# A change to a kernel

A Trainium2 kernel in Tile for eight cores. Each change is traced through the code before it is run; then its result is given, and at the end why.

## The inputs

From the reference program:

~~~python
kernel_name = 'mk_decoder_postln_d1_seqx_r2_18be3a'
~~~

The reference program's inputs, by name, type and shape, before any split over the cores:

~~~text
x: bfloat16 [16, 256, 2048]
ctx_4096: bfloat16 [16, 256, 2048]
L0_ffn_W_base: bfloat16 [2048, 2048]
L0_ffn_gate_W: bfloat16 [8, 2048]
L0_ffn_A: bfloat16 [8, 8, 2048]
L0_ffn_B: bfloat16 [8, 2048, 8]
~~~

## The kernel

This version passes the check below.

~~~python
import contextlib
import ml_dtypes
import numpy as np
from concourse import bass, mybir
from concourse import replica_groups as rg
from concourse.libnrt import PhysicalAddress
BF = mybir.dt.bfloat16
F32 = mybir.dt.float32
U32 = mybir.dt.uint32
I32 = mybir.dt.int32
ACTF = mybir.ActivationFunctionType
ALU = mybir.AluOpType
AX = mybir.AxisListType
L = 2048
EPS = 1e-5
LN2 = 0.6931471805599453
NST = 3
RATIO = 0.0
LEAD = 1200.0
BLAGS = [0, 8, 1, 2, 3, 4, 5, 6, 7]
def input_shard_spec():
    ax = ("core_a", "core_b", "hbm")
    return {
        "x": (ax, None, None),
        "ctx_4096": (ax, None, None),
        "L0_ffn_W_base": (ax, None),
        "L0_ffn_B": (None, ax, None),
    }
def dft_tables():
    n1 = np.arange(128)
    d1 = np.zeros((128, 128))
    d1[:, 0] = 1.0
    d1[:, 1] = np.cos(np.pi * n1)
    for k in range(1, 64):
        d1[:, 2 * k] = np.cos(2 * np.pi * k * n1 / 128)
        d1[:, 2 * k + 1] = -np.sin(2 * np.pi * k * n1 / 128)
    fwd = np.zeros((16, 128, 128))
    inv = np.zeros((16, 128, 128))
    zw = np.zeros((16, 128, 72))
    gw8 = np.zeros((8, 128, 128))
    gw0 = np.zeros((8, 128, 128))
    for g in range(16):
        for j in range(4):
            s = 4 * g + j
            if s == 0:
                ent = [(0, 0), (1024, 0)]
                ent += [(128 * k2, t) for k2 in range(1, 8) for t in (0, 1)]
                ent += [(64 + 128 * k2, t) for k2 in range(8) for t in (0, 1)]
            else:
                ent = [(s + 128 * k2, t) for k2 in range(16) for t in (0, 1)]
            for m, (k, im) in enumerate(ent):
                o = 32 * j + m
                k1 = k % 128
                mult = 1.0 if k in (0, 1024) else 2.0
                real_slot = {0: 0, 64: 1}.get(k1)
                for n2 in range(16):
                    th = 2 * np.pi * k * n2 / L
                    c, sn = np.cos(th), np.sin(th)
                    if real_slot is not None:
                        fwd[g, n2 * 8 + real_slot, o] = -sn if im else c
                        inv[g, o, n2 * 8 + real_slot] = mult * (-sn if im else c) / L
                    else:
                        fwd[g, n2 * 8 + 2 * j, o] = -sn if im else c
                        fwd[g, n2 * 8 + 2 * j + 1, o] = c if im else sn
                        inv[g, o, n2 * 8 + 2 * j] = mult * (-sn if im else c) / L
                        inv[g, o, n2 * 8 + 2 * j + 1] = mult * (c if im else sn) / L
                for bi, b in enumerate(BLAGS):
                    th = 2 * np.pi * k * b / L
                    c, sn = np.cos(th), np.sin(th)
                    cb = 1.0
                    if real_slot is not None:
                        terms = [(real_slot, c, c)]
                    else:
                        terms = [(2 * j, c, c), (2 * j + 1, sn, sn)]
                    for q, zv, gv in terms:
                        if bi == 0:
                            zw[g, o, 64 + q] = mult * zv / L
                            gw0[g // 2, 64 * (g % 2) + 8 * (g // 2) + q, o] = cb * gv
                        else:
                            zw[g, o, (bi - 1) * 8 + q] = mult * zv / L
                            gw8[g // 2, 64 * (g % 2) + (bi - 1) * 8 + q, o] = cb * gv
    part = lambda t: np.ascontiguousarray(t.transpose(1, 0, 2)).reshape(128, -1)
    d1m = np.concatenate([d1[:64], d1[1:65]])
    d1m[127] *= 0.5
    tabs = [np.eye(128), np.concatenate([d1, d1m], axis=1), d1.T.copy(), part(fwd), part(zw), part(gw8), part(gw0), part(inv)]
    return [np.ascontiguousarray(t).astype(ml_dtypes.bfloat16) for t in tabs]
def route(arm, src, dst):
    base = arm.logical - arm.logical % 8
    ps = rg.logical_to_physical_core_id(base + src, arm.node_id_4)
    pd = rg.logical_to_physical_core_id(base + dst, arm.node_id_4)
    return PhysicalAddress.from_phys(pd, node_id=arm.node_id_4), rg.get_dma_mask_from_physical(ps, pd)
def kernel(tc, ins, outs):
    nc = tc.nc
    groups = [list(range(8))]
    x = ins["x"][:].flatten_outer_dims()
    ctx = ins["ctx_4096"][:].flatten_outer_dims()
    wb, gate, la, lb = (ins[k] for k in ("L0_ffn_W_base", "L0_ffn_gate_W", "L0_ffn_A", "L0_ffn_B"))
    outv = outs[0][:].flatten_outer_dims().rearrange("(r t p) d -> r t p d", r=8, t=4)
    tabs = dft_tables()
    tab_dram = [nc.inline_tensor(t, name=f"tab{i}") for i, t in enumerate(tabs)]
    load = {"a": 0.0, "v": 0.0}
    def charge(who, ns):
        load[who] += ns
    def cp(out, in_, n, bf=False):
        lead = load["a"] - load["v"]
        if lead > LEAD or (bf and lead > -LEAD):
            charge("v", n * (0.521 if bf else 1.042) + 65)
            nc.vector.tensor_copy(out, in_)
        else:
            charge("a", n * 0.833 + 60)
            nc.scalar.activation(out, in_, ACTF.Copy)
    def trace(gen):
        load.update(a=0.0, v=0.0)
        for _ in gen:
            pass
    stack = contextlib.ExitStack()
    with stack:
        pool = lambda **kw: stack.enter_context(tc.tile_pool(**kw))
        cpool = pool(name="const", bufs=1)
        k4 = pool(name="k4", bufs=2)
        small = pool(name="small", bufs=4)
        psf = [pool(name=f"ps{k}", bufs=2, space=bass.MemoryType.PSUM) for k in range(NST)]
        ppm = pool(name="ppm", bufs=8 - 2 * NST, space=bass.MemoryType.PSUM)
        fpool = pool(name="fft", bufs=1)
        region = [0, 38400, 19200]
        def t4(name):
            return k4.tile([128, L], BF, name=name, tag="r4")
        def bank(which, dtype=F32, name="bk"):
            return which.tile([128, 512 if dtype == F32 else 1024], dtype, name=name, tag="bk")
        def sm(name, n, dtype=F32):
            return small.tile([128, n], dtype, name=name, tag=name)
        consts = [cpool.tile([128, t.shape[1]], BF, name=f"c{i}") for i, t in enumerate(tabs)]
        ident, d1, i1, fwd, zw, gw8, gw0, inv = consts
        xr = [cpool.tile([128, L], BF, name=f"xr{t}") for t in range(4)]
        def ld(eng, out, in_):
            eng.dma_start(out=out, in_=in_)
        cload = lambda eng, i: ld(eng, consts[i][:], tab_dram[i][:])
        ld(nc.sync, xr[0][:], x[0:128, :])
        cload(nc.scalar, 0)
        cload(nc.sync, 1)
        ld(nc.scalar, xr[1][:], x[128:256, :])
        cload(nc.sync, 3)
        cload(nc.scalar, 4)
        ld(nc.sync, xr[2][:], x[256:384, :])
        cload(nc.sync, 2)
        wn = [t4("wn0"), t4("wn1")]
        bn = cpool.tile([128, 2, 128], BF, name="bn")
        for ot in range(2):
            ld(nc.sync, wn[ot][:], wb[ot * 128:(ot + 1) * 128, :])
            for c in range(2):
                ld(nc.sync, bn[:, ot, c * 64:c * 64 + 64].rearrange("o (e r) -> o e r", e=8), lb[:, ot * 128:(ot + 1) * 128, :].rearrange("e o r -> o e r"))
        for i in (5, 6):
            cload(nc.sync, i)
        cxs = {}
        def ctx_load(b):
            cx = cxs[b] = fpool.tile([128, 2, L], BF, name="cx", tag="cx", offset=3 * 19200)
            ld(nc.sync, cx[:], ctx[b * 256:(b + 1) * 256, :].rearrange("(i p) s -> p i s", p=128))
        ctx_load(0)
        cload(nc.sync, 7)
        ld(nc.sync, xr[3][:], x[384:512, :])
        ga = t4("ga")
        ld(nc.sync, ga[:64, :], la[:, :, :].rearrange("e r d -> (e r) d"))
        ld(nc.sync, ga[64:72, :], gate[:, :])
        half = cpool.tile([128, 1], F32, name="half")
        nc.gpsimd.memset(half[:], -0.5)
        iota8 = cpool.tile([128, 8], F32, name="iota8")
        nc.gpsimd.iota(iota8[:], pattern=[[1, 8]], base=0, channel_multiplier=0, allow_small_or_imprecise_dtypes=True)
        warm = sm("warm", 2)
        nc.vector.memset(warm[:, 0:1], 0.0)
        nc.scalar.activation(warm[:, 1:2], warm[:, 0:1], ACTF.Exp)
        def transposes(which, src_of, n, dst_of, rows=128):
            for i0 in range(0, n, 8):
                m = min(8, n - i0)
                ps = bank(which, BF)
                v = ps[:, :m * 128].rearrange("p (i r) -> p i r", i=m)[:, :, :rows]
                for i in range(m):
                    nc.tensor.transpose(v[:, i, :], src_of(i0 + i), ident[:rows, :rows])
                cp(dst_of(i0, i0 + m), v, m * rows, bf=True)
                yield "B" if i0 + 8 >= n else None
        wfull = cpool.tile([128, 8, 2, 16, 128], BF, name="wfull")
        bfull = cpool.tile([128, 8, 256], BF, name="bfull")
        gaT = cpool.tile([128, 16, 72], BF, name="gaT")
        ones = cpool.tile([128, 128], BF, name="ones")
        nc.gpsimd.memset(ones[:], 1.0)
        gsum = cpool.tile([128, 72], F32, name="gsum")
        def row_sums(pps, blocks, n, out):
            ps = bank(pps)
            f = sm("rsum", 4)
            for i in range(n):
                for k in range(16):
                    nc.tensor.matmul(ps[:, i:i + 1], blocks(i, k), ones[:, 0:1], start=(k == 0), stop=(k == 15))
            charge("a", 70)
            nc.scalar.activation(f[:, 0:n], ps[:, 0:n], ACTF.Copy)
            nc.gpsimd.tensor_copy(out[:, 0], f[:, 0:n])
            nc.gpsimd.tensor_copy(f[:, 2:2 + n], out[:, 0])
            nc.gpsimd.tensor_tensor(out[:, 1], f[:, 0:n], f[:, 2:2 + n], ALU.subtract)
        def w_stream():
            bmine = cpool.tile([128, 256], BF, name="bmine")
            wts = []
            f = sm("wmean", 4)
            for ot in range(2):
                nc.scalar.activation(wn[ot][:], wn[ot][:], ACTF.Copy, accum_out=f[:, ot:ot + 1])
                nc.gpsimd.tensor_scalar(f[:, 2 + ot:3 + ot], f[:, ot:ot + 1], 1.0 / L, None, ALU.mult)
                nc.vector.tensor_scalar(wn[ot][:], wn[ot][:], f[:, 2 + ot:3 + ot], None, ALU.subtract)
                charge("a", 1900)
                charge("v", 600)
            for ot in range(2):
                wt = cpool.tile([128, L], BF, name="wt", tag="x2T", bufs=3)
                wts.append(wt)
                wv = wt[:].rearrange("p (k o) -> p k o", k=16)
                yield from transposes(ppm, lambda k: wn[ot][:, k * 128:(k + 1) * 128], 16, lambda a, b: wv[:, a:b, :])
                yield
            yield "sums"
            for ot in range(2):
                ps = bank(ppm, BF)
                nc.tensor.transpose(ps[:, 0:128], bn[:, ot, :], ident[:])
                cp(bmine[:, ot * 128:(ot + 1) * 128], ps[:, 0:128], 128, bf=True)
                yield
            with tc.collective(replica_groups=groups, shared_outs=[wfull[:], bfull[:]], sems=3) as cc:
                inc = []
                for ot in range(2):
                    inc.append(cc.remote_dma_broadcast_einops(
                        wfull[:, :, ot].rearrange("p r k o -> p r (k o)"), wts[ot][:], remote_sem=cc.sems[ot], repeat="R p f -> S p R f"))
                inc.append(cc.remote_dma_broadcast_einops(bfull[:], bmine[:], remote_sem=cc.sems[2], repeat="R p f -> S p R f"))
                for i in range(3):
                    cc.wait_inc(cc.sems[i], inc[i], acquire=[bfull[:] if i == 2 else wfull[:, :, i]])
        def ga_stream():
            yield from transposes(ppm, lambda k: ga[:72, k * 128:(k + 1) * 128], 16, lambda a, b: gaT[:, a:b, :], rows=72)
            ps = bank(ppm)
            for k in range(16):
                nc.tensor.matmul(ps[:, 0:72], ones[:], gaT[:, k, :], start=(k == 0), stop=(k == 15))
            cp(gsum[:], ps[:, 0:72], 72)
        def square_sum(st, c, src):
            junk = small.tile([128, 512], BF, name="junk", tag="junk", bufs=2)
            out = junk[:]
            if len(src.shape) == 2:
                out = junk[:, 0:src.shape[1]]
            if len(src.shape) == 3:
                out = out.rearrange("p (n m) -> p n m", m=src.shape[2])
            charge("a", 512 * 0.833 + 160)
            nc.scalar.activation(out, src, ACTF.Square, accum_out=st[:, 1, c:c + 1])
        def stats(st, eps):
            r = small.tile([128, 12], F32, name="lnr", tag="lnr", bufs=8)
            nc.vector.reduce_sum(r[:, 0:2], st[:], axis=AX.X)
            g = nc.gpsimd
            g.tensor_scalar(r[:, 2:4], r[:, 0:2], 1.0 / L, None, ALU.mult)
            g.tensor_tensor(r[:, 4:5], r[:, 2:3], r[:, 2:3], ALU.mult)
            g.tensor_tensor(r[:, 5:6], r[:, 3:4], r[:, 4:5], ALU.subtract)
            g.tensor_scalar(r[:, 6:7], r[:, 5:6], 0.0, eps, ALU.max, ALU.add)
            g.tensor_scalar(r[:, 8:9], r[:, 2:3], -1.0, None, ALU.mult)
            g.tensor_tensor(r[:, 7:8], r[:, 6:7], half[:], ALU.pow)
            g.tensor_scalar(r[:, 11:12], r[:, 7:8], 0.0625, None, ALU.mult)
            g.tensor_tensor(r[:, 10:11], r[:, 6:7], r[:, 7:8], ALU.mult)
            g.tensor_scalar(r[:, 9:10], r[:, 6:7], EPS, None, ALU.mult)
            return r
        def last_stats(st, eps):
            r = sm("lns", 12)
            col = lambda i: r[:, i:i + 1]
            v = nc.vector
            v.reduce_sum(r[:, 0:2], st[:], axis=AX.X)
            v.tensor_scalar(col(2), col(0), 1.0 / L, None, ALU.mult)
            v.tensor_scalar(col(3), col(0), col(2), None, ALU.mult)
            v.tensor_scalar(col(4), col(1), col(3), 1.0 / L, ALU.subtract, ALU.mult)
            v.tensor_scalar(col(5), col(4), 0.0, eps, ALU.max, ALU.add)
            v.tensor_scalar(col(6).bitcast(I32), col(5).bitcast(I32), -0.5, float(0x5F1FFFF9), ALU.mult, ALU.add)
            v.tensor_scalar(col(8), col(5), -0.703952253, None, ALU.mult)
            v.tensor_scalar(col(9), col(5), -0.5, None, ALU.mult)
            for y, c, c0, out in ((6, 8, 1.68191391, 10), (10, 9, 1.5, 7)):
                v.scalar_tensor_tensor(col(11), col(y), col(y), col(c), ALU.mult, ALU.mult)
                v.scalar_tensor_tensor(col(out), col(11), c0, col(y), ALU.add, ALU.mult)
            charge("v", 1000)
            return r
        def normalize(r, ap, n=L):
            nc.vector.tensor_scalar(ap, ap, r[:, 2:3], r[:, 7:8], ALU.subtract, ALU.mult)
            charge("v", n * 0.26 + 65)
        lr1, lr2 = {}, {}
        def fft_stream(t):
            k = t % NST
            pps = psf[k]
            xt = xr[t]
            wide = lambda name, dtype=BF: fpool.tile([128, L], dtype, name=name, tag=f"w{k}", bufs=2, offset=region[k])
            nine = lambda name: fpool.tile([128, 9, 128], BF, name=name, tag=f"m{k}", bufs=3, offset=region[k] + 8192)
            F = fpool.tile([128, 16, 128], BF, name="F", tag=f"F{k}", offset=region[k] + 8192 + 6912)
            xT = wide("xT")
            xv = xt[:].rearrange("p (n m) -> p m n", m=16)
            tv = xT[:, 0:L].rearrange("p (i r) -> p i r", i=16)
            yield from transposes(pps, lambda j: xv[:, j, :], 16, lambda a, c: tv[:, a:c, :])
            S1 = wide("S1")
            sv = S1[:, 0:L].rearrange("p (g n q) -> p n g q", g=16, n=16)
            for h in range(4):
                ps = bank(pps)
                for j in range(4):
                    nc.tensor.matmul(ps[:, j * 128:(j + 1) * 128], tv[:, 4 * h + j, :], d1[:, 0:128], start=True, stop=True)
                cp(sv[:, 4 * h:4 * h + 4], ps[:].rearrange("p (n g q) -> p n g q", n=4, g=16), 512)
                yield "B" if h == 3 else None
            S2w = wide("S2")
            S2 = S2w[:, 0:L].rearrange("p (g r) -> p g r", g=16)
            yield from transposes(pps, lambda g: S1[:, g * 128:(g + 1) * 128], 16, lambda a, c: S2[:, a:c, :])
            sq = S2
            for h in range(4):
                ps = bank(pps)
                pv = ps[:].rearrange("p (g r) -> p g r", g=4)
                for j in range(4):
                    g = 4 * h + j
                    nc.tensor.matmul(pv[:, j, :], fwd[:, g * 128:(g + 1) * 128], S2[:, g, :], start=True, stop=True)
                gs = slice(4 * h, 4 * h + 4)
                nc.scalar.activation(F[:, gs, :], pv, ACTF.Copy)
                nc.vector.tensor_tensor(sq[:, gs, :], F[:, gs, :], F[:, gs, :], ALU.mult)
                charge("a", 490)
                charge("v", 335)
                yield "B" if h == 3 else None
            Zr = nine("Zr")
            for h in range(2):
                za = bank(pps)
                for j in range(8):
                    g = 8 * h + j
                    nc.tensor.matmul(za[:, j * 64:(j + 1) * 64], sq[:, g, :], zw[:, g * 72:g * 72 + 64], start=True, stop=True)
                cp(Zr[:, 1:9, h * 64:(h + 1) * 64].rearrange("p b (g q) -> p g b q", g=8), za[:].rearrange("p (g b q) -> p g b q", g=8, b=8), 512)
            zb = bank(pps)
            for g in range(16):
                nc.tensor.matmul(zb[:, g * 8:(g + 1) * 8], sq[:, g, :], zw[:, g * 72 + 64:g * 72 + 72], start=True, stop=True)
            cp(Zr[:, 0, :], zb[:, :128], 128)
            yield
            ZT = nine("ZT")
            yield from transposes(pps, lambda j: Zr[:, j, :], 9, lambda a, c: ZT[:, a:c, :])
            m8, v = sm("m8", 40), sm("v8", 8)
            nc.vector.reduce_sum(m8[:, 33:34], Zr[:, 0, :], axis=AX.X)
            C = []
            for p in range(2):
                ps = bank(pps)
                cols = [(2, 0, 128), (3, 0, 128), (4, 0, 128), (1, 0, 64), (0, 1, 65)] if p == 0 else [(j, 0, 128) for j in range(5, 9)]
                o = 0
                for j, c0, c1 in cols:
                    nc.tensor.matmul(ps[:, o:o + c1 - c0], ZT[:, j, :], i1[:, c0:c1], start=True, stop=True)
                    o += c1 - c0
                C.append(ps)
                nc.vector.max(m8[:, 8 * p:8 * p + 8], ps[:, 0:511 + p])
                yield
            nc.vector.tensor_copy(m8[:, 32:33], C[0][:, 511:512])
            nc.vector.tensor_copy(m8[:, 16:32], m8[:, 0:16])
            nc.vector.max(v[:], m8[:, 0:34])
            nv = sm("nv", 3)
            nc.vector.tensor_scalar(nv[:, 1:2], v[:, 0:1], -1.0, LN2, ALU.mult, ALU.add)
            nc.vector.tensor_scalar(nv[:, 2:3], v[:, 6:7], v[:, 7:8], 0.5, ALU.add, ALU.mult)
            nc.vector.tensor_scalar(nv[:, 0:1], v[:, 0:1], -1.0, None, ALU.mult)
            E, W = nine("E"), nine("W")
            Ef, Wf = (T[:].rearrange("p b a -> p (b a)") for T in (E, W))
            r = sm("rz", 8)
            for p in range(2):
                sl = slice(512 * p, 512 * p + 512)
                nc.scalar.activation(Ef[:, sl], C[p][:], ACTF.Exp, bias=nv[:, 1:2])
                nc.vector.scalar_tensor_tensor(Wf[:, sl], C[p][:], nv[:, 2:3], Ef[:, sl], ALU.is_ge, ALU.mult, accum_out=r[:, 4 + p:5 + p])
            nc.scalar.activation(r[:, 3:4], m8[:, 33:34], ACTF.Exp, bias=nv[:, 0:1])
            nc.vector.scalar_tensor_tensor(r[:, 6:7], m8[:, 33:34], nv[:, 2:3], r[:, 3:4], ALU.is_ge, ALU.mult)
            nc.vector.scalar_tensor_tensor(r[:, 7:8], Wf[:, 511:512], -0.5, r[:, 6:7], ALU.mult, ALU.add)
            nc.vector.tensor_scalar(r[:, 0:1], r[:, 4:5], r[:, 5:6], r[:, 7:8], ALU.add, ALU.add)
            nc.vector.tensor_tensor(r[:, 1:2], r[:, 0:1], r[:, 6:7], ALU.add)
            nc.vector.scalar_tensor_tensor(r[:, 2:3], r[:, 0:1], EPS, r[:, 0:1], ALU.mult, ALU.mult)
            charge("v", 3700)
            charge("a", 1024 * 0.833 + 200)
            yield
            wT = nine("wT")
            yield from transposes(pps, lambda j: W[:, j, :], 8, lambda a, c: wT[:, a:c, :])
            Vr = nine("Vr")
            vv = Vr[:, 1:9, :].rearrange("p h (g b q) -> p b (h g) q", g=2, b=8)
            d1m = d1[:, 128:256]
            for c in range(3):
                ps = bank(pps)
                if c == 2:
                    nc.tensor.matmul(ps[:, 0:128], wT[64:128, 3, :], d1m[64:128, :], start=True, stop=True)
                    cp(Vr[:, 0, :].rearrange("p (o h q) -> p h o q", o=2, h=8), ps[:, 0:128].rearrange("p (h o q) -> p h o q", h=8, o=2), 128)
                else:
                    for i in range(4):
                        o = ps[:, i * 128:(i + 1) * 128]
                        if c or i:
                            nc.tensor.matmul(o, wT[:, (i - 1, 4 + i)[c], :], d1[:, 0:128], start=True, stop=True)
                        else:
                            nc.tensor.matmul(o, wT[0:64, 3, :], d1m[0:64, :], start=True, stop=True)
                    cp(vv[:, 4 * c:4 * c + 4], ps[:].rearrange("p (b g q) -> p b g q", b=4, g=16), 512)
                yield None if c < 2 else "B"
            VT = nine("VT")
            yield from transposes(pps, lambda j: Vr[:, j, :], 9, lambda a, c: VT[:, a:c, :])
            Y = F
            Fv = F[:].rearrange("p (h o) r -> p h o r", o=2)
            for h in range(2):
                pv = [bank(pps)[:].rearrange("p (g r) -> p g r", g=4) for o in range(2)]
                for j in range(4):
                    for tab, blk in ((gw8, 1), (gw0, 0)):
                        for o in range(2):
                            m, rs = 4 * h + j, slice(64 * o, 64 * o + 64)
                            nc.tensor.matmul(pv[o][:, j, :], tab[rs, m * 128:(m + 1) * 128], VT[rs, blk * (1 + m), :], start=bool(blk), stop=not blk)
                for o in range(2):
                    fv = Fv[:, 4 * h:4 * h + 4, o, :]
                    nc.vector.tensor_tensor(fv, fv, pv[o], ALU.mult)
                    charge("v", 600)
                yield
            U = wide("U")
            uv = U[:, 0:L].rearrange("p (n g q) -> p g n q", g=16, n=16)
            for h in range(4):
                ps = bank(pps)
                for j in range(4):
                    g = 4 * h + j
                    nc.tensor.matmul(ps[:, j * 128:(j + 1) * 128], Y[:, g, :], inv[:, g * 128:(g + 1) * 128], start=True, stop=True)
                cp(uv[:, 4 * h:4 * h + 4], ps[:].rearrange("p (g n q) -> p g n q", g=4, n=16), 512)
                yield "B" if h == 3 else None
            UT = wide("UT")
            tv = UT[:, 0:L].rearrange("p (i r) -> p i r", i=16)
            yield from transposes(pps, lambda j: U[:, j * 128:(j + 1) * 128], 16, lambda a, c: tv[:, a:c, :])
            st = small.tile([128, 2, 4], F32, name="st", tag="st")
            for h in range(4):
                ps = bank(pps)
                for j in range(4):
                    nc.tensor.matmul(ps[:, j * 128:(j + 1) * 128], tv[:, 4 * h + j, :], i1[:], start=True, stop=True)
                yv = xt[:].rearrange("p (n m) -> p n m", m=16)[:, :, 4 * h:4 * h + 4]
                nc.vector.scalar_tensor_tensor(yv, yv, r[:, 1:2], ps[:].rearrange("p (m n) -> p n m", m=4), ALU.mult, ALU.add, accum_out=st[:, 0, h:h + 1])
                charge("v", 670)
                square_sum(st, h, yv)
                yield "v" if h == 3 else None
            lr1[t] = (st, r[:, 2:3])
            yield "B"
        cTs, csums = {}, {}
        def ctx_stream(b, pps):
            cT = cTs[b] = fpool.tile([128, 16, 256], BF, name="cT", tag="cT", offset=3 * 19200 + 8192)
            for i in range(2):
                yield from transposes(pps, lambda k: cxs[b][:, i, k * 128:(k + 1) * 128], 16, lambda a, c: cT[:, a:c, i * 128:(i + 1) * 128])
            cs = csums[b] = cpool.tile([128, 256], F32, name="csum", tag="csum")
            ps = bank(pps)
            hl = sm("hl", 4, BF)
            hf = sm("hf", 4)
            row_sums(pps, lambda i, k: cT[:, k, i * 128:(i + 1) * 128], 2, hl[:].rearrange("p (a i) -> p a i", i=2))
            nc.gpsimd.tensor_copy(hf[:], hl[:])
            for i in range(2):
                dg = small.tile([128, 2, 128], BF, name="dg", tag="dg", bufs=1)
                for j in range(2):
                    charge("a", 170)
                    nc.scalar.activation(dg[:, j, :], ident[:], ACTF.Copy, scale=hf[:, 2 * j + i:2 * j + i + 1])
                    nc.tensor.matmul(ps[:, i * 128:(i + 1) * 128], ones[:], dg[:, j, :], start=(j == 0), stop=(j == 1))
            cp(cs[:], ps[:, 0:256], 256)
            yield
        def attn_stream(b):
            pps = (ppm, psf[1])[b]
            x1 = xr[2 * b:2 * b + 2]
            cx, cT = cxs[b], cTs[b]
            P = []
            for i in range(2):
                x1T = t4("x1T")
                tv = x1T[:].rearrange("p (i r) -> p i r", i=16)
                yield from transposes(pps, lambda k: x1[i][:, k * 128:(k + 1) * 128], 16, lambda a, c: tv[:, a:c, :])
                ps = bank(pps)
                st, eps = lr1[2 * b + i]
                lr1[2 * b + i] = stats(st, eps)
                for k in range(16):
                    nc.tensor.matmul(ps[:, 0:256], x1T[:, k * 128:(k + 1) * 128], cT[:, k, :], start=(k == 0), stop=(k == 15))
                mx, r = sm("mx", 4), lr1[2 * b + i]
                sim = small.tile([128, 256], F32, name="sim", tag="sim", bufs=2)
                nc.vector.scalar_tensor_tensor(sim[:], csums[b][:], r[:, 8:9], ps[:, 0:256], ALU.mult, ALU.add)
                nc.vector.reduce_max(mx[:, 0:1], sim[:], axis=AX.X)
                nc.vector.tensor_scalar(mx[:, 1:2], mx[:, 0:1], r[:, 11:12], -1.0, ALU.mult, ALU.mult)
                charge("v", 860)
                Pe = sim
                nc.scalar.activation(Pe[:], sim[:], ACTF.Exp, bias=mx[:, 1:2], scale=r[:, 11:12], accum_out=mx[:, 2:3])
                charge("a", 420)
                yield
                nc.vector.reciprocal(mx[:, 3:4], mx[:, 2:3])
                Pb = small.tile([128, 256], BF, name="Pb", tag="Pb", bufs=2)
                nc.vector.tensor_scalar(Pb[:], Pe[:], mx[:, 3:4], None, ALU.mult)
                charge("v", 400)
                P.append(Pb)
                yield "B"
            for i in range(2):
                z = x1[i]
                st = small.tile([128, 2, 4], F32, name="st", tag="st")
                for h in range(4):
                    ps = bank(pps)
                    sl = slice(h * 512, (h + 1) * 512)
                    for j in range(2):
                        nc.tensor.matmul(ps[:], P[j][:, i * 128:(i + 1) * 128], cx[:, j, sl], start=(j == 0), stop=(j == 1))
                    nc.vector.scalar_tensor_tensor(z[:, sl], ps[:], lr1[2 * b + i][:, 10:11], z[:, sl], ALU.mult, ALU.add, accum_out=st[:, 0, h:h + 1])
                    charge("v", 670)
                    square_sum(st, h, z[:, sl])
                    yield "v" if h == 3 else None
                lr2[2 * b + i] = stats(st, lr1[2 * b + i][:, 9:10])
                yield
        ffn_state = {}
        def ffn_gate(t, pps):
            x2 = xr[t]
            x2T = cpool.tile([128, L], BF, name="x2T", tag="x2T", bufs=3)
            tv = x2T[:].rearrange("p (i r) -> p i r", i=16)
            yield from transposes(pps, lambda k: x2[:, k * 128:(k + 1) * 128], 16, lambda a, c: tv[:, a:c, :])
            hT = small.tile([128, 128], BF, name="hT", tag="hT", bufs=3)
            st = small.tile([128, 2, 5 if t == 3 else 4], F32, name="fst", tag="fst3" if t == 3 else "fst", bufs=1 if t == 3 else 3)
            ffn_state[t] = (x2T, hT, st)
            lg = bank(pps)
            for k in range(16):
                nc.tensor.matmul(lg[:, 0:72], x2T[:, k * 128:(k + 1) * 128], gaT[:, k, :], start=(k == 0), stop=(k == 15))
            ls = sm("ls", 72)
            r = lr2[t]
            nc.vector.scalar_tensor_tensor(ls[:], gsum[:], r[:, 8:9], lg[:, 0:72], ALU.mult, ALU.add)
            charge("v", 150)
            yield "v"
            m8, fx, wd = sm("g8", 8), sm("gf", 8), sm("wd", 16)
            ix = sm("gi", 8, U32)
            nc.vector.max(m8[:], ls[:, 64:72])
            nc.vector.max_index(ix[:], m8[:], ls[:, 64:72])
            nc.vector.tensor_copy(fx[:, 0:2], ix[:, 0:2])
            nc.vector.tensor_scalar(fx[:, 2:3], m8[:, 1:2], m8[:, 0:1], None, ALU.subtract)
            nc.scalar.activation(fx[:, 3:4], fx[:, 2:3], ACTF.Exp, scale=r[:, 7:8])
            nc.vector.tensor_scalar(fx[:, 4:5], fx[:, 3:4], 0.5, 0.5, ALU.mult, ALU.add)
            nc.vector.reciprocal(fx[:, 5:6], fx[:, 4:5])
            nc.vector.tensor_tensor(fx[:, 6:7], fx[:, 5:6], fx[:, 3:4], ALU.mult)
            nc.vector.tensor_scalar(wd[:, 0:8], iota8[:], fx[:, 0:1], fx[:, 5:6], ALU.is_equal, ALU.mult)
            nc.vector.tensor_scalar(wd[:, 8:16], iota8[:], fx[:, 1:2], fx[:, 6:7], ALU.is_equal, ALU.mult)
            nc.vector.tensor_tensor(wd[:, 0:8], wd[:, 0:8], wd[:, 8:16], ALU.add)
            hw = small.tile([128, 128], BF, name="hw", tag="hw", bufs=2)
            nc.vector.tensor_tensor(
                hw[:, 0:64].rearrange("p (e r) -> p e r", e=8),
                ls[:, 0:64].rearrange("p (e r) -> p e r", e=8),
                wd[:, 0:8].rearrange("p (e o) -> p e o", o=1).to_broadcast([128, 8, 8]),
                ALU.mult,
            )
            nc.vector.tensor_copy(hw[:, 64:128], hw[:, 0:64])
            charge("v", 2200)
            yield "B"
            pt = bank(pps, BF)
            nc.tensor.transpose(pt[:, 0:128], hw[:], ident[:])
            cp(hT[:], pt[:, 0:128], 128, bf=True)
            yield
        def ffn_cols(t, hs):
            x2 = xr[t]
            x2T, hT, st = ffn_state[t]
            pieces = [(512 * h, 512) for h in hs]
            if t == 3:
                pieces[-1:] = [(1536, 256), (1792, 256)]
            for i, (c0, n) in enumerate(pieces):
                ps = bank(ppm)
                blk = slice(c0 // 128, (c0 + n) // 128)
                odd = i % 2
                rs = slice(64 * odd, 64 * odd + 64)
                experts = lambda start: nc.tensor.matmul(ps[:, 0:n], hT[rs, :], bfull[:].rearrange("p r o -> p (r o)")[rs, c0:c0 + n], start=start, stop=not start)
                if odd:
                    experts(True)
                for k in range(16):
                    nc.tensor.matmul(ps[:, 0:n], x2T[:, k * 128:(k + 1) * 128], wfull[:].rearrange("p r t k o -> p (r t) k o")[:, blk, k, :],
                                     start=(k == 0 and not odd), stop=(k == 15 and bool(odd)))
                    if k % 2:
                        yield "hold"
                if not odd:
                    experts(False)
                sl = slice(c0, c0 + n)
                nc.vector.scalar_tensor_tensor(x2[:, sl], ps[:, 0:n], 1.0, x2[:, sl], ALU.mult, ALU.add, accum_out=st[:, 0, i:i + 1])
                charge("v", 670)
                square_sum(st, i, x2[:, sl])
                yield
        def ffn_out(t, pieces=1):
            x2 = xr[t]
            r = last_stats(ffn_state[t][2], lr2[t][:, 9:10])
            n = L // pieces
            for p in range(pieces):
                normalize(r, x2[:, p * n:(p + 1) * n], n)
                ld(nc.sync, outv[0, t, :, p * n:(p + 1) * n], x2[:, p * n:(p + 1) * n])
            yield
        def finish(t):
            lt = fpool.tile([128, 7, L], BF, name=f"land{t}", offset=t % 2 * 28672)
            shared = [lt[:], fence[:]] if t == 0 else [lt[:]]
            with tc.collective(replica_groups=groups, shared_outs=shared, sems=8, alternate_barrier_sems=True) as cc:
                trace(ffn_out(t, 4))
                for arm in tc.SwitchCoreId([mybir.EngineType.Pool], n=128):
                    rank = arm.logical % 8
                    masks = {r: route(arm, r, 0)[1] for r in range(1, 8)}
                    most = max(m.bit_count() for m in masks.values())
                    near = [r for r in masks if masks[r].bit_count() == most]
                    far = [r for r in masks if r not in near]
                    plan = [(ranks, p, cc.sems[2 * p + i]) for p in range(4) for i, ranks in enumerate((near, far))]
                    if rank == 0:
                        cc.wait_entry_barrier(synchronizes=shared)
                    else:
                        pa, mask = route(arm, rank, 0)
                        to = dict(pid=pa.pnc, routing_id=pa.rid, dma_engine_mask=mask)
                    for ranks, p, sem in plan:
                        sl = slice(p * 512, (p + 1) * 512)
                        if rank == 0 and ranks:
                            runs = []
                            for r in ranks:
                                if runs and runs[-1][1] == r:
                                    runs[-1][1] = r + 1
                                else:
                                    runs.append([r, r + 1])
                            cc.wait_inc(sem, sum(masks[r].bit_count() for r in ranks), acquire=[lt[:, a - 1:b - 1, sl] for a, b in runs])
                            for a, b in runs:
                                nc.gpsimd.dma_start(out=outv[a:b, t, :, sl].rearrange("r p d -> p r d"), in_=lt[:, a - 1:b - 1, sl])
                        elif rank in ranks:
                            cc.remote_dma(lt[:, rank - 1, sl], xr[t][:, sl], remote_sem=sem, **to)
        def merge(a, b, ratio):
            due = 0.0
            for _ in a:
                yield
                due += ratio
                while due >= 1:
                    due -= 1
                    next(b, None)
            yield from b
        def seq(*gens):
            for g in gens:
                yield from g
        def upto(gen, n):
            for _ in range(n):
                next(gen)
            return gen
        trace(fft_stream(0))
        ws = w_stream()
        for tag in ws:
            if tag == "sums":
                break
        f1 = upto(fft_stream(1), 8)
        trace(ws)
        trace(f1)
        trace(ctx_stream(0, ppm))
        trace(ga_stream())
        trace(attn_stream(0))
        ctx_load(1)
        g0 = upto(ffn_gate(0, ppm), 4)
        c0 = upto(ffn_cols(0, range(4)), 8)
        trace(g0)
        trace(merge(seq(fft_stream(2), ctx_stream(1, psf[2]), ffn_gate(1, psf[2]), fft_stream(3), attn_stream(1)), c0, RATIO))
        fence = cpool.tile([128, 2], F32, name="fence")
        for i in range(2):
            nc.gpsimd.tensor_copy(fence[:, i:i + 1], lr2[2 + i][:, 7:8])
        finish(0)
        trace(ffn_gate(2, psf[2]))
        trace(ffn_cols(1, range(4)))
        finish(1)
        trace(ffn_gate(3, psf[2]))
        trace(ffn_cols(2, range(4)))
        finish(2)
        trace(ffn_cols(3, range(4)))
        finish(3)
~~~

## The check

Each version is built for the chip and then run in the instruction-level simulator with its race detector on. The run must end, and the outputs must be finite and agree with the reference within bounds. A version can fail by a data race, a semaphore race, a deadlock, NaN or inf, wrong values, a read of memory that it has not written, or a refusal by the build. The simulator fills memory that was never written with NaN and refuses most reads of bytes that still belong to an earlier tile. Tile gives a tile its slot at its first write; tiles of one tag take their slots in the order in which the code first writes them, while other ready work may be reordered; a deadlock over slots is found when the kernel is built.

## Change 1, to the kernel above

~~~diff
--- before.py
+++ after.py
@@ -199,11 +199,9 @@
             wts = []
             f = sm("wmean", 4)
             for ot in range(2):
-                nc.scalar.activation(wn[ot][:], wn[ot][:], ACTF.Copy, accum_out=f[:, ot:ot + 1])
+                nc.gpsimd.tensor_scalar(wn[ot][:], wn[ot][:], 1.0, 0.0, ALU.mult, ALU.add, accum_out=f[:, ot:ot + 1])
                 nc.gpsimd.tensor_scalar(f[:, 2 + ot:3 + ot], f[:, ot:ot + 1], 1.0 / L, None, ALU.mult)
-                nc.vector.tensor_scalar(wn[ot][:], wn[ot][:], f[:, 2 + ot:3 + ot], None, ALU.subtract)
-                charge("a", 1900)
-                charge("v", 600)
+                nc.gpsimd.tensor_scalar(wn[ot][:], wn[ot][:], f[:, 2 + ot:3 + ot], None, ALU.subtract)
             for ot in range(2):
                 wt = cpool.tile([128, L], BF, name="wt", tag="x2T", bufs=3)
                 wts.append(wt)
~~~

### Trace

1. The diff has one hunk, in `w_stream`, inside `for ot in range(2)`.
   - The ScalarE Copy with `accum_out=f[:, ot:ot + 1]` becomes a `nc.gpsimd.tensor_scalar` with two immediates (1.0, 0.0), mult and add, and the same accumulator column.
   - The in-place subtraction of the mean moves from `nc.vector` to `nc.gpsimd`.
   - `charge("a", 1900)` and `charge("v", 600)` go.
   - Buffers touched are `wn[0]`, `wn[1]` ([128, 2048] bf16, tag "r4") and `f` ([128, 4] fp32, tag "wmean"). No PSUM bank, semaphore, shape or pool tag changes.

2. Values. For ot=0, `wn[0]` is 1.0·w, which in bf16 is the same number, and column 0 should hold the sum of 2048 elements. The next line writes f[:, 2:3] = f[:, 0:1]/2048. The last line subtracts it from `wn[0]`. For ot=1 the columns are 1 and 3. If the accumulator sums with op1 = add, the column equals what the ScalarE Copy gave, up to fp32 summation order. With 0.0 as second scalar, neither an added scalar nor a seed shifts it. Arithmetic does not differ.

3. Does the chain on one engine lose an ordering? All three instructions now sit on Pool: write `wn[ot]` and f[:, ot], read f[:, ot], then read f[:, 2+ot] and `wn[ot]`. The Trainium skill's page "GPSIMD Engine Reference" says consecutive Pool instructions are no barrier between the Q7 cores, and warns of a read of partitions that a different core wrote. Here every operand covers all 128 partitions with the same start, so core k reads only its own 16 partitions. Tile also tracks these read-after-write pairs. No race.

4. Who fills `wn[ot]` before the first read? `ld(nc.sync, wn[ot][:], wb[...])` writes all 2048 columns, and the Pool instruction reads the same tile, so Tile makes it wait for the DMA. The readers afterwards are the transposes `wn[ot][:, k * 128:(k + 1) * 128]`, which depend on the Pool subtraction. Tag "r4" has two slots, both taken by `wn`; `ga = t4("ga")` is written only after the release of `wn[0]`, as before. Accessors changed engine, not order. No cycle appears: the new Pool instructions wait only for that DMA.

5. Earlier Pool instructions in the code are the memset of `half`, the iota and the memset of `ones`, and `stats` is not reached until attention. The broadcasts come later, after the transposes, which already needed the subtraction. Nothing waits backwards.

6. The removed charges. `load` feeds only the engine choice in `cp`. For the first `cp` in `w_stream`, the lead changes by 2·(1900−600) = 2600 ns relative to before, so some copies may go to ScalarE instead of VectorE. Both branches copy PSUM to SBUF with legal dtypes, and Tile orders either. No correctness effect.

7. Is each operand legal for its engine? GpSimd has no PSUM operand here; `wn` and `f` are both in SBUF. The plain subtraction takes a [128,1] fp32 pointer scalar on bf16 data. That form differs from the surviving Pool operations, whose scalars are immediates, but it is an ordinary elementwise form.

8. Is `accum_out` legal on Pool? The printed kernel uses it on ScalarE (`activation`) and VectorE (`scalar_tensor_tensor`) only. No Pool instruction of the kernel carries an accumulator. In the Trainium skill, the accumulator is described as part of the ScalarE activation and of the VectorE datapath: the VectorE page splits an op with accumulator output into a main instruction and an accumulator read, and the accumulator flops belong to the DVE's ALU slices. The GPSIMD page describes eight Q7 cores running a software loop per opcode, and names no accumulator; its reductions are separate. An accumulator read sent to Pool would thus have no register to read. The Trainium skill does not state a build check for it, so refusal is an inference from that hardware split.

9. Low precision: the accumulator column is fp32, so a check on low-precision accumulation has nothing to object to.

10. Forecast: ordering, slots and values hold. The riskiest point is `accum_out=f[:, ot:ot + 1]` on `nc.gpsimd`, an instruction form that only the other two engines are shown to have. A refusal by the build is the likeliest end and would come before any run; otherwise the version would pass.

Verdict before the run: the build refuses it (chance of passing: 35 in 100).

### Result

The version was refused by the build.

~~~text
AssertionError: tensor_scalar on nc.gpsimd: accum_out (TensorScalarCacheReduce) is a Vector-engine-only form (neuron-cc: NCC_IBIR766); use nc.vector.tensor_scalar
~~~

## Trying a fix

Step 8 found it: the message refuses `accum_out=f[:, ot:ot + 1]` with `tensor_scalar` on `nc.gpsimd` as a Vector-engine-only form (NCC_IBIR766). Only that line is at fault; the proven ScalarE Copy supplies the sum, with its charge, and the subtraction stays on Pool.

~~~diff
--- before.py
+++ after.py
@@ -200,7 +200,8 @@
             f = sm("wmean", 4)
             for ot in range(2):
-                nc.gpsimd.tensor_scalar(wn[ot][:], wn[ot][:], 1.0, 0.0, ALU.mult, ALU.add, accum_out=f[:, ot:ot + 1])
+                nc.scalar.activation(wn[ot][:], wn[ot][:], ACTF.Copy, accum_out=f[:, ot:ot + 1])
                 nc.gpsimd.tensor_scalar(f[:, 2 + ot:3 + ot], f[:, ot:ot + 1], 1.0 / L, None, ALU.mult)
                 nc.gpsimd.tensor_scalar(wn[ot][:], wn[ot][:], f[:, 2 + ot:3 + ot], None, ALU.subtract)
+                charge("a", 1900)
             for ot in range(2):
                 wt = cpool.tile([128, L], BF, name="wt", tag="x2T", bufs=3)
~~~

No accumulator is left on a Pool instruction, and the sum comes from a line that passed before. The new risk is the first fault hiding a second: the Pool subtraction takes a [128, 1] fp32 pointer scalar on 2048 bf16 columns, a form not printed on Pool elsewhere. It is plain elementwise work, so a refusal is unlikely. Tile orders the accesses across engines; slots and counts stay the same. Chance of passing: 92 in 100.

The patched version passed the check.

The run confirms that the accumulator output on Pool was the refused form and that nothing behind it fails the check; the patched version was not run on a chip. The patch cures the fault. It gives up half of the change, the move of the sum off ScalarE, and keeps the subtraction on Pool. The message names `nc.vector.tensor_scalar` as another place for the sum. The restored `charge("a", 1900)` was not tested alone.

## Why change 1 failed

The rule comes from the build's message: a `tensor_scalar` with an accumulator output is a form of the Vector engine, whatever engine takes the plain op. The Trainium skill's VectorE page fits this, since it treats such an op as a main instruction plus an accumulator read. Before the change the sum came from a ScalarE `activation`, which has an accumulator output of its own, so the rule did not apply.

On a chip. The build refuses this version, so no program exists and nothing reaches a chip.

The trace in hindsight. Step 8 decided it and marked the refusal as an inference, which the message confirms. One clause of it is too wide: the Trainium skill's page "GPSIMD Engine Reference" does name accumulators, in its advice to unroll a Q7 kernel's own loop. Those are values inside such a loop and not an accumulator output of an instruction, so the conclusion stands.

Step 7 says that the surviving Pool operations take immediates as scalars. That is false for `g.tensor_scalar(r[:, 6:7], r[:, 5:6], 0.0, eps, ALU.max, ALU.add)`: both calls of `stats` pass a [128, 1] column as `eps`, `r[:, 2:3]` of `fft_stream` or `lr1[2 * b + i][:, 9:10]`. What was new is such a scalar on 2048 bf16 columns, and the patched version shows that the check accepts it.

Recounted: the removed charges take 1900 − 600 = 1300 ns per trip from the lead, 2600 ns over two, as step 6 has it. The patched version charges 1900 ns per trip to ScalarE and nothing to VectorE, which puts the lead 1200 ns above the first kernel's over two trips. That shift too stays within the check. What step 2 says of an accumulator with 1.0 and 0.0 was not tested by the patched version, which sums with the ScalarE Copy.

To carry over. When an instruction that carries `accum_out` is moved to another engine, check that the engine has the accumulating form of that op, apart from whether it has the plain op; `tensor_scalar` is accepted on Pool here, but with `accum_out` only on VectorE.
